# A change to a kernel

A Trainium2 kernel in raw Bass. Each change is traced through the code before it is run; then its result is given, and at the end why.

## The inputs

From the reference program:

~~~python
kernel_name = 'mk_gnn_preln_d2_gnn_r8_7b115a'
~~~

The reference program's inputs, by name, type and shape:

~~~text
x: float32 [12500, 128]
src: int32 [212500]
dst: int32 [212500]
edge_type_8: int32 [212500]
L0_gnn_W_rel: float32 [8, 128, 128]
L0_gnn_W_self: float32 [128, 128]
L0_gnn_b_conv: float32 [128]
L0_gnn_ln1_g: float32 [128]
L0_gnn_ln1_b: float32 [128]
L0_gnn_ln2_g: float32 [128]
L0_gnn_ln2_b: float32 [128]
L0_gnn_W1: float32 [128, 512]
L0_gnn_b1: float32 [512]
L0_gnn_W2: float32 [512, 128]
L0_gnn_b2: float32 [128]
L1_gnn_coeffs_t: float32 [3]
L1_gnn_lin_weight: float32 [3, 128, 128]
L1_gnn_lin_bias: float32 [3, 128]
L1_gnn_att_src: float32 [3, 1, 4, 32]
L1_gnn_att_dst: float32 [3, 1, 4, 32]
~~~

## The kernel

This version passes the check below. Parts that the changes do not touch are left out, as marked.

~~~python
import concourse.bass as bass
import numpy as np
from concourse import mybir
from contextlib import ExitStack
P = 128
N, E, D, R, H = 12500, 212500, 128, 8, 512
HEADS, HC = 4, 32
BLOCKS = -(-N // P)
TAIL_ROWS = N - (BLOCKS - 1) * P
CHUNKS = 16
GROUP = CHUNKS * P
GROUPS = -(-E // GROUP)
# ... lines 13 to 15 left out
WIDE = 14
ROUNDS = BLOCKS // WIDE
TURNS = 2
FIRST_TURN = 2
EARLY = 6
STORES = 4
STORE_W = STORES * R * D
XT = D + HEADS
HD = HC + 1
# ... lines 25 to 42 left out
assert AHEAD - 1 == (MAIN - 3) // SLOTS - LAG and (BLOCKS + SHIFT) % QUAD == 0 and BLOCKS % WIDE == 0 and FIRST_TURN + -(-CHUNKS // TURNS) <= WIDE and EARLY < WIDE - 4 and BLOCKS % BATCH == 0 and GROUPS % SLOTS == 0 and BLOCKS % 2 == 0 and (MAIN - 3) % SLOTS == 0
# ... lines 44 to 54 left out
class Chain:
    def __init__(self, eng, sem, base=0):
        self.eng, self.sem, self.base, self.n = eng, sem, base, 0
    def step(self, ins):
        self.beside(ins)
        self.wait()
    def beside(self, ins):
        self.n += 1
        ins.then_inc(self.sem, 1)
# ... lines 64 to 85 left out
        self.sem = sem
# ... lines 87 to 113 left out
def build(nc, x, src, dst, typ, W_rel, W_self, b_conv, g1, b1n, g2, b2n, W1, b1, W2, b2,
# ... lines 115 to 120 left out
    with ctx:
        sb = lambda name, shape, dt=f32: ctx.enter_context(nc.sbuf_tensor(name, shape, dt))
        pb = lambda name, shape, dt=f32: ctx.enter_context(nc.psum_tensor(name, shape, dt))
        sem = lambda name: ctx.enter_context(nc.semaphore(name))
# ... lines 125 to 170 left out
        A, Y, X = (sb(name, [P, QUAD, D]) for name in ("A", "Y", "X"))
# ... lines 172 to 176 left out
        G = sb("G", [P, SLOTS, CHUNKS, XT])
        onehot = sb("onehot", [P, CHUNKS, P])
        M = sb("M", [P, CHUNKS, HEADS, HD])
# ... lines 180 to 182 left out
        Z = sb("Z", [P, 5, HEADS])
# ... lines 184 to 187 left out
        z = sb("z", [P, CHUNKS, HEADS])
        z2 = sb("z2", [P, CHUNKS, HEADS])
        place = sb("place", [P, 3])
        inv = sb("inv", [P, QUAD, HEADS])
        rel0 = sb("rel0", [P, CHUNKS])
        nkey = sb("nkey", [P, CHUNKS])
        fresh = sb("fresh", [P, CHUNKS])
        low1 = sb("low1", [P, CHUNKS])
        runs = sb("runs", [P, CHUNKS])
        away = sb("away", [P, CHUNKS])
        g_flat = G[:, :, :, :].rearrange("p s a b -> p (s a b)")
        o_flat = onehot[:, :, :].rearrange("p a b -> p (a b)")
        m_flat = M[:, :, :, :].rearrange("p c h k -> p (c h k)")
        edges2 = lambda flat: flat[:, 0:GROUPS * CHUNKS].rearrange("p (g c) -> p g c", c=CHUNKS)
        dst_flat, key_flat = o_flat[0:GROUPS, 0:GROUP], m_flat[0:GROUPS, 0:GROUP]
        dst_raw, src_raw = dst_flat.bitcast(i32), key_flat.bitcast(i32)
        typ_flat = g_flat[0:GROUPS, STORE_W + 4 * D:STORE_W + 4 * D + GROUP]
        typ_raw = typ_flat.bitcast(i32)
        by_chunk = lambda flat, c: flat.rearrange("g (p c) -> g c p", c=CHUNKS)[:, c, :]
        s_flat = agg[:, BLOCKS + 1:, :].rearrange("p b d -> p (b d)")
        linw = s_flat[:, 0:3 * D].rearrange("p (k d) -> p k d", k=3)
        wcomb = s_flat[:, 3 * D:4 * D]
        a8 = s_flat[:, 4 * D:5 * D + 2 * HEADS]
        small = s_flat[:, 5 * D + 2 * HEADS:5 * D + 2 * HEADS + 12]
        linb, atts, acomb, bcomb = small[:, 0:3], small[:, 3:9].rearrange("p (k b) -> p k b", k=2), small[:, 9:11], small[:, 11:12]
        turn = s_flat[:, 5 * D + 24:5 * D + 24 + GROUPS].bitcast(i32)
        xw = g_flat[:, 0:STORE_W].rearrange("p (s n) -> p s n", s=STORES)
        hs = g_flat[:, STORE_W:STORE_W + 2 * D].rearrange("p (s n) -> p s n", s=2)
        hT = g_flat[:, STORE_W + 2 * D:STORE_W + 4 * D].rearrange("p (s n) -> p s n", s=2)
        hid = w_all[:, 0:2 * H].rearrange("p (s n) -> p s n", s=2)
        xt_sbuf = w_all[:, 0:QUAD * XT].rearrange("p (j k) -> p j k", k=XT)
        tT = Y[:, :, :].rearrange("p j d -> p (j d)")
        w_self = w_all[:, R * D:]
        self_row = w_all[:, 0:H].rearrange("p (j d) -> p j d", j=QUAD)
        self_col = w_all[:, H:2 * H]
        agg_flat = agg[:, :, :].rearrange("p b d -> p (b d)")
        S = agg_flat[:, 0:(BLOCKS + 1) * XT].rearrange("p (b k) -> p b k", k=XT)
        w_flat = w_all[:, 0:2 * RUNS * P]
        miss = w_flat[:, 0:RUNS * P].bitcast(bf16).rearrange("p (s j d) -> p s j d", s=2, j=RUNS)
        hit = w_flat[:, RUNS * P:2 * RUNS * P].rearrange("p (j d) -> p j d", j=RUNS)
        prod = w1[:, :].rearrange("p (c q j) -> p c q j", c=CHUNKS, j=RUNS)
        w2_flat = w2[:, :, :].rearrange("p c d -> p (c d)")
        cand = w2_flat[:, 0:256].rearrange("p (j h c) -> p j h c", j=RUNS, h=HEADS)
        in_run = w2_flat[:, 256:384].rearrange("p (s j c) -> p s j c", s=2, j=RUNS)
        off_run = w2_flat[:, 384:512].rearrange("p (s j c) -> p s j c", s=2, j=RUNS)
        keyed = cand[:, :, 0, :]
        compact = m_flat[0:GROUPS, 0:GROUPS]
        e_flat = edge[:, :, :].rearrange("p c q -> p (c q)")
        first4, late, touch, order4 = (e_flat[0:GROUPS, k * QUADS:(k + 1) * QUADS] for k in (0, 1, 2, 4))
        compact4 = e_flat[0:QUADS, 3 * QUADS:4 * QUADS]
        ones = iota1[:, 0:1]
        quad = pb("quad", [P, 2048])
        banks = [quad[:, k * 512:k * 512 + 512] for k in range(4)] + [pb(f"bank{i}", [P, 512])[:, :] for i in range(4, 8)]
        pick_key = banks[5][:, RUNS * 2 * HEADS:RUNS * 2 * HEADS + 2 * CHUNKS].rearrange("p (k c) -> p k c", k=2)
        row_ps = banks[7][:, 0:3 * D].rearrange("p (k d) -> p k d", k=3)
        node_key = banks[7][:, 3 * D:3 * D + 2 * CHUNKS].rearrange("p (k c) -> p k c", k=2)
        rest_key = banks[7][:, 3 * D + 2 * CHUNKS:3 * D + 3 * CHUNKS]
        picks = [onehot[:, :, :], m_flat[:, 0:CHUNKS * P].rearrange("p (a b) -> p a b", b=P)]
        s_const, s_pool, s_load, s_edges, s_weights, s_rows, s_ident = (sem(n) for n in (
# ... lines 247 to 253 stand in the diff
        h_norm, h_ready, hT_ps, hT_sb, xw_ps, xwB_ps, xwA_sb, xwB_sb = (sem(n) for n in (
            "h_norm", "h_ready", "hT_ps", "hT_sb", "xw_ps", "xwB_ps", "xwA_sb", "xwB_sb"))
        s_store = [sem(f"s_store{k}") for k in range(STORES)]
        tables_ready = [sem("tables_ready0"), sem("tables_ready1")]
        idx_ready = [sem("idx_ready0"), sem("idx_ready1")]
        gathered = [[sem(f"gathered{k}_{i}") for i in range(SLOTS)] for k in range(2)]
        last_gathered = [sem(f"last_gathered{k}") for k in range(PARTS)]
        oh_ready, agg_done, c_group = (sem(n) for n in ("oh_ready", "agg_done", "c_group"))
        again_free, again_idx, again_gathered = sem("again_free"), sem("again_idx"), sem("again_gathered")
        again_oh, again_done, c_again = sem("again_oh"), sem("again_done"), sem("c_again")
        c_dense = sem("c_dense")
        agg_set, self_rows, self_t, self_sb, self_ps, self_done = (sem(n) for n in (
            "agg_set", "self_rows", "self_t", "self_sb", "self_ps", "self_done"))
        s_xt, s_mid, s_back, mid_ready, dense_over = (sem(n) for n in ("s_xt", "s_mid", "s_back", "mid_ready", "dense_over"))
        (input_done, y_read, norm2_done, norm3_done, affine_done, gelu_done, t_ps, t_sb, up_ps, up_sb,
         down_ps, xt_ps, xt_sb) = (sem(n) for n in (
             "input_done", "y_read", "norm2_done", "norm3_done", "affine_done", "gelu_done", "t_ps", "t_sb",
             "up_ps", "up_sb", "down_ps", "xt_ps", "xt_sb"))
        idx_turned, state_set, c_att, c_list, c_prep = (sem(n) for n in ("idx_turned", "state_set", "c_att", "c_list", "c_prep"))
        groups, listed = Attention(sem, "group"), Attention(sem, "listed")
        rest_free, rest_idx, rest_gathered = sem("rest_free"), sem("rest_idx"), sem("rest_gathered")
        fin_done, s_out, c_fin = sem("fin_done"), sem("s_out"), sem("c_fin")
        DST_BANKS = (3, 6, 4, 5)
        def turns_of(b):
            n = (b - FIRST_TURN) * TURNS
            return [k for k in range(n, n + TURNS) if 0 <= k < CHUNKS]
        dve_stop, pe_stop, sp_stop, pool_stop, act_stop = (Stops(sem(f"{n}_stop")) for n in ("dve", "pe", "sp", "pool", "act"))
        def load_block(eng, g):
            return eng.value_load(plan[0:1, bass.ds(g, 1), 0:1], min_val=0, max_val=BLOCKS - 1)
        def load_count(eng):
            return eng.value_load(count[0:1, 0:1], min_val=1, max_val=GROUPS)
        def load_rest(eng, i):
            ways = eng.value_load(rest[0:1, 2, bass.ds(i, 1)], min_val=1, max_val=BLOCKS * RUNS)
            passes = eng.value_load(rest[0:1, 3, bass.ds(i, 1)], min_val=0, max_val=GROUPS * BLOCKS * RUNS)
            return ways, passes
        def rest_block(i):
            return rest[0:1, 1, bass.ds(i, 1)]
        def load_redo(eng, i):
            return eng.value_load(redo[0:1, bass.ds(i, 1)], min_val=0, max_val=BLOCKS - QUAD)
        def load_late(eng, i):
            return eng.value_load(redo[0:1, bass.ds(i, 1)], min_val=0, max_val=first_of(AHEAD) - QUAD)
        def load_redo_count(eng):
            return eng.value_load(redo_count[0:1, 0:1], min_val=1, max_val=QUADS)
        def load_rest_group(eng, i):
            return eng.value_load(rest[0:1, 0, bass.ds(i, 1)], min_val=0, max_val=GROUPS - 1)
        def load_rows(eng, lo, hi, done):
            eng.dma_start(x_res[:, lo:hi, :], x[lo * P:hi * P, :].rearrange("(b p) d -> p b d", p=P)).then_inc(done, 16)
        def load_x(eng, q):
            lo, hi = q * BATCH, min((q + 1) * BATCH, BLOCKS - 1)
            eng.dma_start(x_res[:, lo:hi, :], x[lo * P:hi * P, :].rearrange("(b p) d -> p b d", p=P)).then_inc(s_x[lo // WIDE], 16)
        block = ctx.enter_context(nc.Block())
        @block.sync
        def _(sp):
            full = (GROUPS - 1) * GROUP
            load_rows(sp, 0, EARLY // 2, s_early)
            sp.dma_start(w_all[:, 0:R * D].rearrange("p (r e) -> p r e", r=R), W_rel.rearrange("r d e -> d r e")).then_inc(s_weights, 16)
            sp.dma_start(w_all[:, R * D:], W_self).then_inc(s_weights, 16)
            sp.dma_start(rows[:, 0, :], b_conv.rearrange("(o d) -> o d", o=1).to_broadcast([P, D])).then_inc(s_rows, 16)
            sp.wait_ge(s_edges_set, 3)
            sp.wait_ge(s_x[0], 16 * (WIDE // BATCH))
            for tile, arr in ((src_raw, src), (typ_raw, typ), (dst_raw, dst)):
# ... lines 315 to 371 left out
        def _(pool):
# ... lines 373 to 389 left out
            g.tensor_scalar(key_flat, src_raw, float(R), None, ALU.mult).then_inc(edges_ready, 1)
            g.tensor_copy(typ_flat, typ_raw).then_inc(edges_ready, 1)
            pool.wait_ge(edges_ready, 2)
            g.tensor_tensor(key_flat, key_flat, typ_flat, ALU.add).then_inc(edges_ready, 1)
            g.tensor_copy(dst_flat, dst_raw).then_inc(edges_ready, 1)
# ... lines 395 to 450 left out
            def att_gather(gr, s, first=False):
                pool.wait_ge(idx_ready[1], gr + 1)
                if not first:
                    pool.wait_ge(groups.msg_ready, (gr - SLOTS) * 3 + 3)
                    pool.wait_ge(groups.tail_ready, gr - SLOTS + 1)
                elif s == MAIN % SLOTS:
                    pool.wait_ge(rest_free, n + 1)
                pool_stop(pool)
                gather(xt_table, s, XT, gathered[1][s])
            for s in range(SLOTS):
                att_gather(s, s, True)
            for i in range(0, (MAIN - SLOTS) // SLOTS):
                for s in range(SLOTS):
                    att_gather(i * SLOTS + s + SLOTS, s)
            for gr in range((MAIN // SLOTS) * SLOTS, MAIN):
                att_gather(gr, gr % SLOTS)
        @block.scalar
        def _(act):
            a = nc.scalar
            load_rows(act, EARLY // 2, EARLY, s_early)
            load_rows(act, EARLY, WIDE - 4, s_x[0])
            load_rows(act, WIDE - 4, WIDE, s_x[0])
            for q in (2, 3):
                load_x(act, q)
            def load_ahead(i, j):
                q = (i + 2) * (WIDE // BATCH) + j // BATCH
                if j % BATCH == 2 and q < BATCHES:
                    if q == BATCHES - 1:
                        act.wait_ge(s_const, 1)
                    load_x(act, q)
                if j == WIDE - 1 and i + 3 == ROUNDS:
                    act.dma_start(x_res[0:TAIL_ROWS, BLOCKS - 1, :], x[(BLOCKS - 1) * P:N, :]).then_inc(s_x[ROUNDS - 1], 16)
            def load_weights(i, j):
                if (i, j) == (1, 0):
                    act.dma_start(w1[:, :], W1).then_inc(s_load, 16)
                if (i, j) == (1, 4):
                    act.dma_start(w2[:, :, :], W2.rearrange("(c p) d -> p c d", p=P)).then_inc(s_load, 16)
                if (i, j) == (1, 6):
                    act.wait_ge(s_const, 2)
                    act.dma_start(linw[:, :, :], lin_w.rearrange("b o i -> o b i")).then_inc(s_load, 16)
                for k, v in enumerate((g1, b1n, b2)):
                    if (i, j) == (2, 4 * k):
                        act.dma_start(rows[:, k + 1, :], v.rearrange("(o d) -> o d", o=1).to_broadcast([P, D])).then_inc(s_load, 16)
                if (i, j) == (3, 0):
                    act.dma_start(coef[:, :], coeffs.rearrange("(o d) -> o d", o=1).to_broadcast([P, 3])).then_inc(s_load, 16)
                with nc.allow_non_contiguous_dma("small columns"):
                    if (i, j) == (3, 4):
                        act.dma_start(cols[:, 0:1], g2.rearrange("(p o) -> p o", o=1)).then_inc(s_load, 16)
                    if (i, j) == (3, 6):
                        act.dma_start(cols[:, 1:2], b2n.rearrange("(p o) -> p o", o=1)).then_inc(s_load, 16)
                    if (i, j) == (4, 0):
                        act.dma_start(b1col[:, :], b1.rearrange("(c p) -> p c", p=P)).then_inc(s_load, 16)
                    if (i, j) == (4, 4):
                        act.dma_start(linb[:, :], lin_b.rearrange("b o -> o b")).then_inc(s_load, 16)
                    if (i, j) == (4, 6):
                        act.dma_start(atts[:, 0, :], att_src.rearrange("b q h c -> (q h c) b")).then_inc(s_load, 16)
                    if (i, j) == (4, 12):
                        act.dma_start(atts[:, 1, :], att_dst.rearrange("b q h c -> (q h c) b")).then_inc(s_load, 16)
            act.sem_inc(xwB_sb, 2)
# ... lines 510 to 519 stand in the diff
            act.wait_ge(s_rows, 16)
            act.wait_ge(early_norm, 1)
# ... lines 522 to 527 stand in the diff
                        act.wait_ge(h_norm, 1)
                    if j == WIDE - 2 and i + 1 < ROUNDS:
                        act.wait_ge(h_norm, i + 2)
                    evict_high(i * WIDE + j, j)
                    load_ahead(i, j)
                    load_weights(i, j)
                    if j == BATCH:
                        a.activation(agg[:, i * WIDE:(i + 1) * WIDE, :], rows[:, 0:1, :].to_broadcast([P, WIDE, D]), ACT.Copy).then_inc(agg_set, 1)
            def first_indices(k, slots):
                for s in slots:
                    a.copy(idx[:, s, :], idx_all[:, s, :]).then_inc(idx_ready[k], 1)
            def next_indices(k, gr, s, done):
                act.wait_ge(gathered[k][s], done)
                a.copy(idx[:, s, :], idx_all[:, bass.ds(gr + SLOTS, 1), :].rearrange("p a c -> p (a c)")).then_inc(idx_ready[k], 1)
            act.wait_ge(idx_set, 1)
            act.wait_ge(s_const, 5)
            first_indices(0, range(SLOTS))
            def again_index(i, free):
                group = load_rest_group(act, i)
                act.wait_ge(again_free, free)
                act_stop(act)
                a.copy(idx[:, AGAIN, :], idx_all[:, bass.ds(group, 1), :].rearrange("p a c -> p (a c)")).then_inc(again_idx, 1)
            def load_indices(gr):
                act.wait_ge(gathered[0][seat(gr)], 16 * CHUNKS * (use_of(gr) - 1))
                a.copy(idx[:, seat(gr), :], idx_all[:, gr, :]).then_inc(idx_ready[0], 1)
            act.wait_ge(s_plan, 2)
            n = load_count(act)
            act.wait_ge(gathered[0][AGAIN], 16 * CHUNKS)
            again_index(0, 1)
            for gr in range(SLOTS, 2 * SLOTS - 1):
                load_indices(gr)
            with act.Fori(0, n) as i:
                again_index(i + 1, i + 2)
            act.wait_ge(again_idx, n + 1)
            act_stop(act)
            for gr in range(2 * SLOTS - 1, (LAG + 1) * SLOTS):
                load_indices(gr)
            def row_of(tile, lo, j):
                return tile[:, bass.ds(lo + j, 1), :].rearrange("p a d -> p (a d)")
            def input_norm(n, lo):
                if not isinstance(n, int) or n:
                    act.wait_ge(xt_ps, n)
                act_stop(act)
                for j in range(QUAD):
                    a.activation(Y[:, j, :], row_of(x_res, lo, j), ACT.Relu,
                                 bias=shift_all[:, bass.ds(lo + j, 1)], scale=rstd_all[:, bass.ds(lo + j, 1)]).then_inc(input_done, 1)
            def first_gelu(n):
                act.wait_ge(affine_done, n + 1)
                a.activation(A[:, :, :], A[:, :, :], ACT.Gelu).then_inc(gelu_done, 1)
            def turned(n, k, func):
                act.wait_ge(t_ps, n * 2 + k + 1)
                act_stop(act)
                a.activation(tT, banks[0][:, :], func).then_inc(t_sb, 1)
            def forward(n):
                act.wait_ge(y_read, n + 1)
                turned(n, 0, ACT.Copy)
                if not isinstance(n, int) or n:
                    act.wait_ge(s_xt, n * 16)
                for c in range(H // P):
                    act.wait_ge(up_ps, n * (H // P) + c + 1)
                    a.activation(hid[:, c % 2, :], banks[1 + c % 2][:, :], ACT.Gelu, bias=b1col[:, c:c + 1]).then_inc(up_sb, 1)
            def self_scalar(m, count):
                for j in range(count):
                    a.activation(self_row[:, j, :], row_of(x_res, m * QUAD, j), ACT.Relu,
                                 bias=shift_all[:, bass.ds(m * QUAD + j, 1)], scale=rstd_all[:, bass.ds(m * QUAD + j, 1)]).then_inc(self_rows, 1)
                act.wait_ge(self_t, m + 1)
                a.copy(self_col[:, 0:count * P], banks[0][:, 0:count * P]).then_inc(self_sb, 1)
            def quad_scalar(n, lo, last, own):
                if not last:
                    load_indices(n * SLOTS + (LAG + 1) * SLOTS)
                if own:
                    if not isinstance(n, int) or n:
                        act.wait_ge(s_xt, n * 16)
                    self_scalar(n, QUAD)
                    if last:
                        self_scalar(n + 1, BLOCKS - AHEAD * QUAD)
                input_norm(n, lo)
                if not last:
# ... lines 606 to 623 left out
            def att_scalar(kind, n, k, s):
# ... lines 625 to 632 left out
                act_stop(act)
# ... lines 634 to 636 left out
                act_stop(act)
                for c in range(ACT_FROM, CHUNKS):
                    for hd in range(HEADS):
                        ins = a.activation(M[:, c, hd, 0:HC], G[:, s, c, hd * HC:(hd + 1) * HC], ACT.Copy, scale=M[:, c, hd, HC:HD])
                ins.then_inc(kind.tail_ready, 1)
            def listed_index(i, free):
                group = load_rest_group(act, i)
                act.wait_ge(rest_free, free)
                act_stop(act)
                a.copy(idx[:, MAIN % SLOTS, :], idx_all[:, bass.ds(group, 1), :].rearrange("p a c -> p (a c)")).then_inc(rest_idx, 1)
# ... lines 647 to 657 left out
            act_stop(act)
# ... lines 659 to 669 left out
        def _(dve):
# ... lines 671 to 687 left out
                dve.sem_inc(done, 1)
            def first_stats(c, lo, hi):
                for j in range(lo, hi - 1):
                    block_stats(0, j)
                c.step(v.bn_stats(stats[:, hi - 1, :], x_res[:, hi - 1, :]))
            def first_means(c, lo, hi):
                for j in range(lo, hi - 1):
                    v.bn_aggr(mv[:, j, :], stats[:, j, :])
                c.step(v.bn_aggr(mv[:, hi - 1, :], stats[:, hi - 1, :]))
            rs = wide_rstd[:, :]
            WIDE_STEPS = 3 + 4 + 4 * NEWTON + 2
            FIRST_STEPS = 1 + 2 * (2 + 4 + 4 * NEWTON + 2)
            c = ch
            c.beside(v.memset(wide_rstd[:, :], 0.0))
            dve.wait_ge(s_early, 32)
            dve_stop(dve)
            first_stats(c, 0, EARLY)
            first_means(c, 0, EARLY)
            rsqrt_head(c, 0, EARLY)
            for k in range(NEWTON):
                rsqrt_newton(c, 0, EARLY)
            norm_columns(c, 0, early_norm, 0, EARLY)
            dve.wait_ge(s_x[0], 32)
            dve_stop(dve)
            first_stats(c, EARLY, WIDE)
            def rest_stats(c, j):
                if j < 0:
                    first_means(c, EARLY, WIDE)
                    rsqrt_head(c, EARLY, WIDE)
                else:
                    rsqrt_newton(c, EARLY, WIDE)
                if j == NEWTON - 1:
                    norm_columns(c, 0, h_norm, EARLY, WIDE)
                    assert c.n == FIRST_STEPS, (c.n, FIRST_STEPS)
            def more_stats(i, j):
                base = i * WIDE_STEPS + FIRST_STEPS
                if j < 4:
                    lo, hi = (0, 4, 8, 12, WIDE)[j:j + 2]
                    if j == 0:
                        dve.wait_ge(s_x[i + 1], 16 * (WIDE // BATCH + (1 if i + 2 == ROUNDS else 0)))
                        dve_stop(dve)
                    for k in range(lo, hi - 1):
                        block_stats(i + 1, k)
                    ins = v.bn_stats(stats[:, hi - 1, :], x_res[:, bass.ds((i + 1) * WIDE + hi - 1, 1), :].rearrange("p a d -> p (a d)"))
                    if j == 3:
                        Chain(dve, c_dve, base).beside(ins)
                if j == 4:
                    dve.wait_ge(c_dve, base + 1)
                    dve_stop(dve)
                if j in (4, 5):
                    for k in range((j - 4) * (WIDE // 2), (j - 3) * (WIDE // 2)):
                        ins = v.bn_aggr(mv[:, k, :], stats[:, k, :])
                    Chain(dve, c_dve, base).beside(ins)
                if j == 6:
                    dve.wait_ge(c_dve, base + 3)
                    dve_stop(dve)
                    rsqrt_head(Chain(dve, c_dve, base + 3))
                if j in (7, 8, 9):
                    rsqrt_newton(Chain(dve, c_dve, base + 7 + 4 * (j - 7)))
                if j == 10:
# ... lines 748 to 761 stand in the diff
                v.tensor_copy(xw[:, b % STORES, 0:512], banks[1 + 3 * s][:, :]).then_inc(xwA_sb, 1)
            def low_round(i, j, turns, more, last):
                if not last:
                    turned(i * WIDE + j + 1, 1 - j % 2, turns)
                for k in more:
                    more_stats(i, k)
                evict_low(i * WIDE + j, j % 2)
            turned(0, 0, [])
            rest_stats(c, -1)
            for j in range(NEWTON):
                turned(j + 1, 1 - j % 2, [])
                rest_stats(c, j)
                evict_low(j, j % 2)
            FIRST_MORE = {NEWTON: (0, 1), NEWTON + 1: (2, 3)}
            for j in range(NEWTON, WIDE):
                low_round(0, j, [], FIRST_MORE.get(j, (j - 1,)), False)
            for i in range(1, ROUNDS - 1):
                for j in range(WIDE):
                    low_round(i, j, [], (j,), False)
            for j in range(WIDE):
                low_round(ROUNDS - 1, j, turns_of(j + 1), (), j == WIDE - 1)
            dve.wait_ge(s_pool, 10)
            ch = Chain(dve, c_plan)
            for q in range(CHUNKS // 4):
                dve.wait_ge(dst_ps, q + 1)
                dve_stop(dve)
                ch.beside(v.tensor_copy(dst16[:, :, :].rearrange("p g c -> p c g")[:, 4 * q:4 * q + 4, :],
                                        banks[DST_BANKS[q]][:, 0:4 * GROUPS].rearrange("p (c g) -> p c g", c=4)))
            ch.beside(v.tensor_reduce(spanc[:, 1:2], dst_flat, AX.X, ALU.max))
            ch.beside(v.tensor_reduce(spanc[:, 0:1], dst_flat[:, 0:LAST], AX.X, ALU.min))
            ch.beside(v.tensor_reduce(spanc[:, 4:5], dst_flat[:, LAST:], AX.X, ALU.min))
            ch.step(v.tensor_scalar(spanc[:, 5:6], iotap[0:GROUPS, :], float(GROUPS - 1), float(1 << 20), ALU.is_equal, ALU.mult))
            ch.step(v.tensor_tensor(spanc[:, 4:5], spanc[:, 4:5], spanc[:, 5:6], ALU.add))
            ch.step(v.tensor_tensor(spanc[:, 0:1], spanc[:, 0:1], spanc[:, 4:5], ALU.min))
            ch.step(v.tensor_tensor(spani[:, :], spanc[:, 1:2], spanc[:, 0:1], ALU.subtract))
            ch.step(v.tensor_scalar(spani[:, :], spani[:, :], 7, None, ALU.arith_shift_right))
            ch.step(v.tensor_scalar(spanc[:, 2:3], spani[:, :], 1.0, None, ALU.add))
            dve.sem_inc(s_setdve, 1)
            ch.step(v.tensor_copy(spani[:, :], spanc[:, 0:1]))
            ch.step(v.tensor_scalar(spani[:, :], spani[:, :], 7, None, ALU.arith_shift_right))
            ch.step(v.tensor_copy(spanc[:, 3:4], spani[:, :]))
            dve.wait_ge(s_setpe, 1)
            ch.step(v.tensor_copy(base_all[:, :], banks[1][:, 0:GROUPS]))
            ch.step(v.tensor_copy(turn, base_all[:, :]))
            ch.step(v.tensor_scalar(plan[:, :, 0], turn[0:1, :], 7, None, ALU.arith_shift_right))
            dve.sem_inc(s_plan, 1)
            ch.step(v.tensor_scalar(turn, turn, P - 1, None, ALU.bitwise_and))
            ch.beside(v.tensor_scalar(sel[:, 0, :], turn, iotap[:, :], None, ALU.is_le))
            ch.step(v.tensor_scalar(sel[:, 1, :], turn, iotap[:, :], None, ALU.is_gt))
            ch.step(v.tensor_scalar(pen[:, :, :], sel[:, :, :], 1.0, BIG, ALU.subtract, ALU.mult))
            c = Chain(dve, c_prep)
            step1, step2 = edges2(o_flat), edges2(m_flat)
            by_place = lambda tile: tile.rearrange("p g c -> p c g")
            run_place, dst_place = by_place(run_all[:, :, :]), by_place(dst16[:, :, :])
            fresh_place = o_flat[:, 0:CHUNKS * GROUPS].rearrange("p (c g) -> p c g", g=GROUPS)
            for q in range(CHUNKS // 4):
                lo = max(4 * q, 1)
                piece = banks[DST_BANKS[q]][:, 0:4 * GROUPS].rearrange("p (c g) -> p c g", c=4)
                c.beside(v.tensor_tensor(fresh_place[:, lo:4 * q + 4, :], piece[:, lo - 4 * q:, :], dst_place[:, lo - 1:4 * q + 3, :], ALU.not_equal))
# ... lines 821 to 1194 left out
                dve.sem_inc(rest_free, 1)
            c = Chain(dve, c_att)
            for gr in range(2):
                prepare(groups, c, row_of(nkey_all, gr), row_of(run_all, gr), gr % 2)
            scores(groups, c, 0, 0, (gathered[1][0], 16 * CHUNKS))
            assert c.n == START
            def finish(n, lo, tile, stored):
                f = S[:, bass.ds(lo, QUAD), :].rearrange("p b (h k) -> p b h k", h=HEADS)
                c = Chain(dve, c_fin, n * 3)
                if stored is not None:
                    dve.wait_ge(s_out, stored)
                dve_stop(dve)
                c.step(v.tensor_scalar(inv[:, :, :], f[:, :, :, HC:HD].rearrange("p b h o -> p b (h o)"), 1e-16, None, ALU.add))
                c.step(v.reciprocal(inv[:, :, :], inv[:, :, :]))
                c.step(v.tensor_tensor(tile[:, :, :].rearrange("p b (h k) -> p b h k", h=HEADS), f[:, :, :, 0:HC],
                                       inv[:, :, :].rearrange("p b (h o) -> p b h o", o=1).to_broadcast([P, QUAD, HEADS, HC]), ALU.mult))
                v.tensor_tensor(tile[:, :, :], tile[:, :, :], x_res[:, bass.ds(lo, QUAD), :], ALU.add).then_inc(fin_done, 1)
            def round_of(c, gr, s, k, first, last, landed, done=None):
                nodes(groups, c, gr, gr, first)
                if done is not None:
                    finish(done, first_of(done), A, done * 16 if not isinstance(done, int) or done else None)
                if landed:
                    scores(groups, c, (s + 1) % SLOTS, 1 - k, landed)
                edges(groups, c, gr, s, k, (lambda: merge(groups, c, gr - 1, gr - 1, last, 1 - k)) if last is not None else (lambda: None))
            first = load_block(dve, 0)
            c = at(0)
            round_of(c, 0, 0, 0, first, None, (gathered[1][1], 16 * CHUNKS))
            prepare(groups, c, row_of(nkey_all, 2), row_of(run_all, 2), 0)
            MISSED = STEPS["merge"]
            def four_rounds(i, done):
                last = load_block(dve, i * SLOTS)
                for s in range(SLOTS):
                    gr = i * SLOTS + s + 1
                    c = Chain(dve, c_att, gr * PASS + START - MISSED)
                    first = load_block(dve, gr)
                    round_of(c, gr, (s + 1) % SLOTS, (s + 1) % 2, first, last,
                             (gathered[1][(s + 2) % SLOTS], i * (16 * CHUNKS) + 16 * CHUNKS * (1 + (s + 2) // SLOTS)), done if s == 1 else None)
                    prepare(groups, c, row_of(nkey_all, gr + 2), row_of(run_all, gr + 2), (s + 1) % 2)
                    assert c.n == PASS
                    last = first
            for i in range(0, LAG):
                four_rounds(i, None)
            dve.wait_ge(s_back, 16 * -(-BLOCKS // (2 * WIDE)))
            four_rounds(LAG, 0)
            for i in range(LAG + 1, (MAIN - 3) // SLOTS):
                four_rounds(i, i - LAG)
            for gr in (MAIN - 2, MAIN - 1):
                c = Chain(dve, c_att, gr * PASS + START - MISSED - (STEPS["prep"] if gr == MAIN - 1 else 0))
                last, first = load_block(dve, gr - 1), load_block(dve, gr)
                round_of(c, gr, gr % SLOTS, gr % 2, first, last,
                         (gathered[1][(gr + 1) % SLOTS], 16 * CHUNKS * ((gr + 1) // SLOTS + 1)) if gr + 1 < MAIN else None,
                         AHEAD - 1 if gr == MAIN - 1 else None)
            merge(groups, c, MAIN - 1, MAIN - 1, first, (MAIN - 1) % 2)
            n = load_redo_count(dve)
            with dve.Fori(0, n) as i:
                finish(i + AHEAD, load_late(dve, i + 1), Y, i * 16 + 16 * AHEAD)
            finish(n + AHEAD, first_of(AHEAD), X, None)
        @block.tensor
        def _(pe):
            t = nc.tensor
            pe.wait_ge(s_ident, 2)
            pe.wait_ge(s_weights, 32)
            pe_stop(pe)
            def turn_rows(b, s, turns):
# ... lines 1259 to 1264 stand in the diff
                                ident[0:GROUPS, 0:GROUPS])
                t.transpose(banks[7 * s][:, 0:P], hs[:, s, :], ident[:, :]).then_inc(hT_ps, 1)
            def products(b, s):
                pe.wait_ge(hT_sb, b + 1)
                pe.wait_ge(xwA_sb, b + 1)
                pe.wait_ge(xwB_sb, b + 1)
                t.matmul(banks[2 + 3 * s][:, :], hT[:, s, :], w_all[:, 512:1024], start=True, stop=True).then_inc(xwB_ps, 1)
                t.matmul(banks[1 + 3 * s][:, :], hT[:, s, :], w_all[:, 0:512], start=True, stop=True).then_inc(xw_ps, 1)
            turn_rows(0, 0, [])
            with pe.Fori(0, ROUNDS - 1) as i:
                for j in range(WIDE):
                    turn_rows(i * WIDE + j + 1, (j + 1) % 2, [])
                    products(i * WIDE + j, j % 2)
            for j in range(WIDE):
                b = (ROUNDS - 1) * WIDE + j
                if j + 1 < WIDE:
                    turn_rows(b + 1, (j + 1) % 2, turns_of(j + 1))
                products(b, j % 2)
            for q in range(CHUNKS // 4):
                if q == 2:
                    pe.wait_ge(xwA_sb, BLOCKS + 2)
                    pe.wait_ge(xwB_sb, BLOCKS + 2)
                    pe_stop(pe)
                for c in range(4):
                    ins = t.transpose(banks[DST_BANKS[q]][:, c * GROUPS:(c + 1) * GROUPS], by_chunk(dst_flat, 4 * q + c), ident[0:GROUPS, 0:GROUPS])
                ins.then_inc(dst_ps, 1)
            ng = GROUPS
            pe.wait_ge(xwB_sb, BLOCKS + 2)
            pe.wait_ge(s_pool, 10)
            pe.wait_ge(s_setdve, 1)
            pe_stop(pe)
            t.matmul(banks[1][:, 0:GROUPS], spanc[:, 0:1].to_broadcast([GROUPS, P]), ident[0:GROUPS, 0:GROUPS], start=True, stop=True).then_inc(s_setpe, 1)
            pe.wait_ge(s_setdve, 2)
            t.matmul(banks[2][0:QUADS, 0:1], late, ones[0:ng, :], start=True, stop=True)
            t.transpose(banks[0][0:ng, 0:P], span[:, :], ident[:, :]).then_inc(s_setpe, 1)
            pe.wait_ge(s_setdve, 3)
            t.matmul(banks[0][0:QUADS, 8:9], later[0:QUADS, 0:QUADS], quad_col[:, 0:1], start=True, stop=True)
            t.matmul(banks[0][0:ng, 0:2], later[0:ng, 0:ng], spanc[:, 6:8], start=True, stop=True).then_inc(s_setpe, 1)
            pe.wait_ge(s_setdve, 4)
            for q, col in enumerate((10, 3, 5, 9)):
                t.matmul(banks[1][0:1, q * ng:(q + 1) * ng], spanc[:, col:col + 1], compact, start=True, stop=True)
            t.matmul(banks[2][0:1, 0:1], spanc[:, 6:7], ones[0:ng, :], start=True, stop=True)
            t.matmul(banks[2][0:1, 256:256 + QUADS], quad_col[:, 2:3], compact4, start=True, stop=True)
            t.matmul(banks[2][0:1, 300:301], quad_col[:, 0:1], ones[0:QUADS, :], start=True, stop=True)
            t.matmul(banks[2][:, 128:128 + ng], spanc[:, 4:5].to_broadcast([ng, P]), ident[0:ng, 0:ng], start=True, stop=True).then_inc(s_setpe, 1)
            def add_edges(n, s, k, landed, picked=oh_ready, summed=agg_done):
                pe.wait_ge(picked, n + 1)
                for c in range(CHUNKS):
                    if c % (CHUNKS // len(landed)) == 0:
                        pe.wait_ge(*landed[c * len(landed) // CHUNKS])
                        pe_stop(pe)
                    ins = t.matmul(banks[5 + k][:, 0:D], picks[k][:, c, :], G[:, s, c, 0:D], start=(c == 0), stop=(c == CHUNKS - 1))
                ins.then_inc(summed, 1)
            def add_listed():
                pe.wait_ge(s_plan, 2)
                n = load_count(pe)
                with pe.Fori(0, n) as i:
                    ways, passes = load_rest(pe, i)
                    with pe.Fori(0, ways) as u:
                        add_edges(passes + u, AGAIN, 1, [(again_gathered, i * (16 * CHUNKS) + 16 * CHUNKS)], picked=again_oh, summed=again_done)
            def add_group(g):
                landed = [(gathered[0][seat(g)], use_of(g) * (16 * CHUNKS))]
                if g == MAIN - 1:
                    landed = [(last_gathered[k], 16 * CHUNKS // PARTS) for k in range(PARTS)]
                add_edges(g, seat(g), g % 2, landed)
            for g in range(2):
                add_group(g)
            pe.wait_ge(s_setdve, 5)
            pe_stop(pe)
            t.matmul(banks[4][:, 0:XT + HEADS], wcomb, a8, start=True, stop=True)
            t.matmul(banks[4][:, XT + HEADS:2 * (XT + HEADS)], bcomb[:, 0:1].to_broadcast([P, P]), a8, start=True, stop=True)
            for c in range(H // P):
                ins = t.matmul(banks[4][:, 2 * (XT + HEADS) + c:2 * (XT + HEADS) + c + 1], w1[:, c * P:(c + 1) * P], cols[:, 1:2], start=True, stop=True)
            ins.then_inc(s_setpe, 1)
            pe.wait_ge(s_setdve, 6)
            for g in range(2, SLOTS):
                add_group(g)
            add_listed()
            for g in range(SLOTS, LAG * SLOTS):
                add_group(g)
            def flip(done, count):
                pe.wait_ge(done, count)
                pe_stop(pe)
                for j in range(QUAD):
                    ins = t.transpose(banks[0][:, j * P:(j + 1) * P], A[:, j, :], ident[:, :])
                ins.then_inc(t_ps, 1)
            def up(c):
                t.matmul(banks[1 + c % 2][:, :], w1[:, c * P:(c + 1) * P], tT, start=True, stop=True).then_inc(up_ps, 1)
            def down(n, c):
                pe.wait_ge(up_sb, n * (H // P) + c + 1)
                for j in range(QUAD):
                    ins = t.matmul(banks[3][:, j * D:(j + 1) * D], hid[:, c % 2, j * P:(j + 1) * P], w2[:, c, :],
                                   start=(c == 0 and j == 0), stop=(c == H // P - 1 and j == QUAD - 1))
                return ins
# ... lines 1359 to 1369 left out
            def project(n):
                flip(norm3_done, n * QUAD + QUAD)
                pe.wait_ge(t_sb, n * 2 + 2)
                for j in range(QUAD):
                    ins = t.matmul(banks[4 - j // 2][:, (j % 2) * (XT + HEADS):(j % 2 + 1) * (XT + HEADS)], tT[:, j * P:(j + 1) * P], wx[:, :],
                                   start=True, stop=True)
                ins.then_inc(xt_ps, 1)
            def self_tensor(m, count):
                pe.wait_ge(self_rows, m * QUAD + count)
                pe_stop(pe)
                for j in range(count):
                    ins = t.transpose(banks[0][:, j * P:(j + 1) * P], self_row[:, j, :], ident[:, :])
                ins.then_inc(self_t, 1)
                pe.wait_ge(self_sb, m + 1)
                pe_stop(pe)
                for j in range(count):
                    ins = t.matmul(banks[1][:, j * D:(j + 1) * D], self_col[:, j * P:(j + 1) * P], w_self, start=True, stop=True)
                ins.then_inc(self_ps, 1)
# ... lines 1388 to 1413 left out
            def maxima(kind, n, k):
# ... lines 1415 to 1420 left out
                for j in range(RUNS):
                    for hd in range(HEADS):
                        ins = t.matmul(banks[j][:, hd * P:(hd + 1) * P], top[:, j, hd:hd + 1].to_broadcast([P, P]), ident[:, :],
                                       start=False, stop=(hd == HEADS - 1))
                ins.then_inc(kind.max_ps, 1)
            def turn_miss(kind, n, k):
                for j in range(RUNS):
                    ins = t.transpose(banks[4][:, j * 64:j * 64 + 64].bitcast(bf16), miss[:, k, j, :], ident4[:, 0, :])
                ins.then_inc(kind.hit_ps, 1)
            def to_slots(kind, n):
# ... lines 1431 to 1433 left out
                for j in range(RUNS):
                    ins = t.matmul(banks[5][:, j * 2 * HEADS:(j + 1) * 2 * HEADS], hit[:, j, :], Z[:, 1:3, :].rearrange("p a h -> p (a h)"), start=True, stop=True)
                ins.then_inc(kind.node_ps, 1)
            def sums(kind, n):
# ... lines 1438 to 1440 left out
                for c in range(CHUNKS):
# ... lines 1442 to 1447 left out
                    ins = t.matmul(banks[6][:, 0:XT], onehot[:, c, :], M[:, c, :, :].rearrange("p h k -> p (h k)"), start=(c == 0), stop=(c == CHUNKS - 1))
                ins.then_inc(kind.sum_ps, 1)
# ... lines 1450 to 1491 left out
~~~

## The check

Each version is built for the chip and then run in the instruction-level simulator with its race detector on. The run must end, and the outputs must be finite and agree with the reference within bounds. A version can fail by a data race, a semaphore race, a deadlock, NaN or inf, wrong values, a read of memory that it has not written, or a refusal by the build. The simulator fills memory that was never written with NaN and refuses most reads of bytes that still belong to an earlier tile. The race detector takes semaphore waits and drains, with what follows from them, as order. Queue order serves between TensorE's matmuls and transposes, except in the row-tile case below; on another engine it does not order a compute instruction's write after an earlier compute instruction's read, whatever the distance. It also counts as data races, when nothing orders them, two engines on one PSUM bank and 32-partition quadrant, reads included; two matmuls from different row tiles of one tiling mode into one bank and quadrant; and two Pool instructions in which different Q7 cores both read or both write the same 16 partitions, the cores being counted from each operand's start partition. A wait on an engine's compute instruction covers its earlier compute instructions. Most reads of SBUF or PSUM bytes last written under another tensor's name are refused, padding included.

## Change 1, to the kernel above

~~~diff
--- before.py
+++ after.py
@@ -247,7 +247,7 @@
             "s_const", "s_pool", "s_load", "s_edges", "s_weights", "s_rows", "s_ident"))
         s_x = [sem(f"s_x{k}") for k in range(ROUNDS)]
         s_early, early_norm = sem("s_early"), sem("early_norm")
-        dst_ps = sem("dst_ps")
+        dst_ps, idx_turns = sem("dst_ps"), sem("idx_turns")
         edges_ready, idx_set = sem("edges_ready"), sem("idx_set")
         s_edges_set, s_setpe, s_setdve, s_plan = (sem(n) for n in ("s_edges_set", "s_setpe", "s_setdve", "s_plan"))
         c_dve, c_plan = sem("c_dve"), sem("c_plan")
@@ -510,10 +510,17 @@
             def norm(b, s):
                 a.activation(hs[:, s, :], x_res[:, bass.ds(b, 1), :].rearrange("p a d -> p (a d)"), ACT.Relu,
                              bias=shift_all[:, bass.ds(b, 1)], scale=rstd_all[:, bass.ds(b, 1)]).then_inc(h_ready, 1)
+            def turned_rows(b, s):
+                act.wait_ge(hT_ps, b + 1)
+                if b >= 2:
+                    act.wait_ge(xw_ps, b - 1)
+                act_stop(act)
+                a.copy(hT[:, s, :], banks[7 * s][:, 0:P]).then_inc(hT_sb, 1)
             def evict_high(b, j):
                 s = j % 2
-                act.wait_ge(hT_ps, b + 1)
                 norm(b + 2, s)
+                if b + 1 < BLOCKS:
+                    turned_rows(b + 1, 1 - s)
                 act.wait_ge(xwB_ps, b + 1)
                 act.wait_ge(s_store[b % STORES], b // STORES * 16 + 16)
                 a.copy(xw[:, b % STORES, 512:R * D], banks[2 + 3 * s][:, :]).then_inc(xwB_sb, 1)
@@ -522,6 +529,7 @@
             act.wait_ge(s_const, 4)
             for s in range(2):
                 norm(s, s)
+            turned_rows(0, 0)
             for i in range(ROUNDS):
                 for j in range(WIDE):
                     if (i, j) == (0, EARLY - 2):
@@ -748,14 +756,17 @@
                     norm_columns(Chain(dve, c_dve, base + 7 + 4 * NEWTON), i + 1, h_norm)
             dve.sem_inc(xwA_sb, 2)
             def turned(b, s, turns):
-                dve.wait_ge(hT_ps, b + 1)
+                if not turns:
+                    return
+                dve.wait_ge(hT_sb, b + 1)
                 dve_stop(dve)
                 for n, k in enumerate(turns):
                     piece = banks[7 * s][:, P + n * GROUPS:P + (n + 1) * GROUPS]
                     ins = v.tensor_copy(idx_all[:, 0:GROUPS, :].rearrange("p g c -> p c g")[:, k, :], piece)
                     if k == CHUNKS - 1:
                         ins.then_inc(idx_set, 1)
-                v.tensor_copy(hT[:, s, :], banks[7 * s][:, 0:P]).then_inc(hT_sb, 1)
+                    elif n == len(turns) - 1:
+                        ins.then_inc(idx_turns, 1)
             def evict_low(b, s):
                 dve.wait_ge(xw_ps, b + 1)
                 dve.wait_ge(s_store[b % STORES], b // STORES * 16 + 16)
@@ -1259,6 +1270,8 @@
                 pe.wait_ge(h_ready, b + 1)
                 if turns:
                     pe.wait_ge(edges_ready, 4)
+                    if turns[0] >= 2 * TURNS:
+                        pe.wait_ge(idx_turns, turns[0] // TURNS - 1)
                     pe_stop(pe)
                 for n, k in enumerate(turns):
                     t.transpose(banks[7 * s][:, P + n * GROUPS:P + (n + 1) * GROUPS], by_chunk(key_flat, k),
~~~

### Trace

1. The diff, hunk by hunk.
- Hunk 1: declares a new semaphore `idx_turns`.
- Hunk 2: adds `turned_rows` on ACT, which waits `hT_ps`, `xw_ps`, copies `banks[7*s][:, 0:P]` to `hT[:, s, :]` and increments `hT_sb`. `evict_high` loses `act.wait_ge(hT_ps, b + 1)` before `norm(b + 2, s)` and calls `turned_rows(b + 1, 1 - s)` after it.
- Hunk 3: `turned_rows(0, 0)` after `norm(0,0)` and `norm(1,1)`.
- Hunk 4: DVE `turned` returns when `turns` is empty, waits `hT_sb` instead of `hT_ps`, no longer copies `hT`, and increments `idx_turns`.
- Hunk 5: PE `turn_rows` waits `idx_turns` before the index transposes.

2. Numbers. BLOCKS = 98, ROUNDS = 7, GROUPS = 104. In the last round `turns_of(j+1)` serves block b = 85 + j. `turns_of(2)` = [0,1] at b = 86, and `turns_of(9)` = [14,15] at b = 93. Bank 0 is used for even b and bank 7 for odd b. The pieces end at column 128 + 2·104 = 336, inside 512.

3. Does the dropped wait expose `hs`? `norm(b+2, s)` overwrites `hs[:, s, :]`, which the PE transpose of block b reads; that transpose increments `hT_ps` to b+1.
- b = 0: `turned_rows(0, 0)` waited `hT_ps >= 1` earlier on ACT.
- b = 40: `evict_high(39)` called `turned_rows(40, 0)`, which waited `hT_ps >= 41`.
- b = 97: `evict_high(96)` waited `hT_ps >= 98`.
The wait still stands in front of every such norm. The earlier ACT write of `hs[:, s]` is covered too, since that transpose waited `h_ready >= b+1`.

4. ACT's write of `hT[:, s]` for block b against the matmuls of block b-2, which read that slot. `products` issues the `xwB_ps` matmul first and the `xw_ps` matmul second, so `xw_ps` reaches b-1 when `products(b-2)` finishes. A wait on the second matmul covers the first. For b = 2 the wait is `xw_ps >= 1`; for b = 97 it is `xw_ps >= 96`. Both match.
- For b = 0 and 1, `hT` is `g_flat[:, STORE_W + 2D : STORE_W + 4D]`, separate from `hs`, `xw` and `typ_flat` (which starts at STORE_W + 4D). No printed line touches it earlier.
- The reader `products(b)` waits `hT_sb >= b+1`. ACT increments once per block: 1 from hunk 3 plus 97 from b+1 = 1..97, total 98, as DVE did.

5. PE's write of bank 7s for block b against ACT's read for block b-2. PE order is turn(0), turn(1), prod(0), turn(2), prod(1). So prod(b-2) precedes turn(b) and waits `hT_sb >= b-1`, the copy of block b-2. That wait closes the overwrite. ACT's read for block b follows `hT_ps >= b+1`. PE meanwhile writes the other transpose bank or banks 1, 2, 4, 5.

6. ACT and DVE reading one bank. The Trainium skill's page "PSUM — Partial Sum Buffer" says two engines on one bank and quadrant collide even when both read.
- DVE's pieces of block b wait `hT_sb >= b+1`, so ACT's read of that bank is complete. This also orders them after PE's index transposes, which precede the `hT_ps` transpose that ACT waited on.
- ACT's next read of the bank is block b+2, after `hT_ps >= b+3`, which follows PE's writes of b+2; step 7 orders those after DVE.

7. PE's rewrite of the bank against DVE's piece copies two blocks earlier. DVE increments `idx_turns` on the second copy for [0,1] (value 1) through [12,13] (value 7). For [14,15], k = 15 increments `idx_set` instead, and k = 14 has n = 0, so nothing else fires.
- b = 88, turns [4,5]: waits 4//2 - 1 = 1, the copies of b = 86. Same bank 0.
- b = 90, turns [8,9]: waits 3, the copies of b = 88.
- b = 93, turns [14,15]: waits 6, the copies [10,11] of b = 91. Same bank 7.
- b = 86 and 87 have no earlier DVE pieces.

8. Blocks 94 and 95 have empty `turns`, so the `idx_turns` wait is skipped, yet PE transposes into bank 0 and bank 7, columns 0:128. DVE read bank 0 at b = 92 and bank 7 at b = 93. Different columns do not help, by the page of step 6. Does another wait order them?
- DVE last round, j = 7: `turned(92)` then `evict_low(91)`. Checking: `turned(i*WIDE + j + 1)` gives 84 + 7 + 1 = 92 with `turns_of(8)` = [12,13], then `evict_low(84 + 7 = 91)`.
- `xwA_sb` starts at 2, so `evict_low(91)` brings it to 94. `products(b)` waits `xwA_sb >= b+1`, so 94 is awaited first in prod(93).
- PE order: turn(93), prod(92), turn(94), prod(93). Before turn(94), PE has waited only `xwA_sb >= 93`, which is `evict_low(90)`, issued before `turned(92)`.
- Step 2 agrees: b = 84 + m carries `turns_of(m)`, so [12,13] is b = 92 and [14,15] is b = 93.

9. Other waits in front of turn(94).
- `h_ready >= 95` is `norm(94)` in `evict_high(92)`. ACT's earlier waits are `xwB_ps >= 92`, `xw_ps >= 91`, `hT_ps >= 93`, and `s_store[3] >= 91//4·16 + 16 = 368`. With the first use of a slot needing 16, that value stands for the store of block 87, too early. The store lines are left out.
- `hT_sb >= 93` in prod(92) is now ACT's copy. Before the change it was DVE's copy, issued after the pieces, which is what ordered them.
- `idx_turns >= 6` at turn(93) covers only b = 91. The value 7 is never awaited by PE.
- No chain puts DVE's reads of `banks[0][:, 128:336]` at b = 92 before PE's write of `banks[0][:, 0:128]` at b = 94, nor before ACT's read of it in `turned_rows(94, 0)`.

10. Block 95 has the same gap. Turn(95) follows prod(93), which waits `xwA_sb >= 94` = `evict_low(91)`. `turned(93)` is issued after that. PE does not wait `idx_set`, so bank 7 is unordered as well.

11. Deadlock? ACT's `turned_rows(b+1)` needs turn(b+1), which needs `norm(b+1)` (already issued), prod(b-1)'s waits, and `xw_ps >= b`. Prod(b-1) needs `hT_sb >= b` and `xwB_sb >= b`, both issued earlier on ACT. The `idx_turns` waits need `turned(b-2)`, which needs `hT_sb >= b-1`, available. At start `rest_stats` no longer waits on PE. No cycle forms.

12. Semaphores and legality. `hT_sb` has ACT as its only incrementer, and `idx_turns` has DVE. ScalarE may read PSUM and write SBUF in fp32. `b` is a Python int on ACT, so `b >= 2` builds. The body of `Stops` is left out; `act_stop` acts on ACT alone in the printed use and adds no DVE-to-PE edge there.

13. Weighing. The data bytes are ordered everywhere, so values hold. The fault is the bank-level pair of steps 8 to 10: DVE's piece copies at blocks 92 and 93 against PE's transposes at 94 and 95 in the same bank and quadrants, with no wait between them. The lack of order exists on every schedule. The risk to the forecast is a detector that flags bank conflicts only on actual overlap. The version should fail as a data race, first at turn(94) on bank 0.

Verdict before the run: it fails with a data race (chance of passing: 17 in 100).

### Result

The version failed with a data race.

~~~text
PsumBankConflict: PSUM bank conflict (core 0): PE WRITE(quad) and the earlier DVE READ(quad) both use PSUM bank 0, partitions 0-31, and nothing orders them: the earlier instruction is DVE instruction #446 and engine PE is only synchronized with DVE instructions through #444.
Prior Instruction I-17341 : DVE TensorCopy out=[dt.int32@idx_all_set+13:[[1728, 128], [16, 104]]] in=[dt.float32@quad_set+232:[[2048, 128], [1, 104]]]  update:S[idx_turns]++1
Current Instruction I-38889 :  PE Matmult wait:S[h_ready]>=95 out=[dt.float32@quad_set:[[2048, 128], [1, 128]]] in=[dt.float32@ident_set:[[128, 128], [1, 128]], dt.float32@G_set+4096:[[8448, 128], [1, 128]]] start_tensor_calc=True stop_tensor_calc=True is_transpose=True tile_size=(128, 128) tile_position=(0, 0)  update:S[hT_ps]++1
~~~

## Trying a fix

Steps 8 to 10 found this fault. PE's I-38889, waiting `h_ready` >= 95, is the transpose of block 94; DVE's #446, I-17341, is the k = 13 copy of block 92 at column 232. PE knows DVE only through #444. A repair must order both last piece pairs before turn(94) and turn(95); `idx_set`, raised after both, serves in one wait.

~~~diff
--- before.py
+++ after.py
@@ -1292,4 +1292,6 @@
                 b = (ROUNDS - 1) * WIDE + j
                 if j + 1 < WIDE:
+                    if j + 1 == FIRST_TURN + CHUNKS // TURNS:
+                        pe.wait_ge(idx_set, 1)
                     turn_rows(b + 1, (j + 1) % 2, turns_of(j + 1))
                 products(b, j % 2)
~~~

The wait stands before turn(94). `idx_set` rises on the k = 15 copy of block 93, so the copies of blocks 92 and 93 are finished before either bank is rewritten, and ACT's later reads follow PE. That copy needs turn(93), products(91) and earlier evictions, all issued by PE beforehand, so no cycle appears. Remaining risks are left-out code: another increment of `idx_set`, or a later hazard that the first error hid. Chance of passing: 87 in 100.

The patched version passed the check.

The run confirms that the wait before turn(94) orders these bank reuses for the detector; the patched version was not run on a chip. It cures the fault with real order, and the change stays whole. `idx_set` also makes block 94 on bank 0 wait for block 93's copies out of bank 7, so that overlap is given up. A wait for `idx_turns` >= 7 before turn(94), with the wait on `idx_set` moved to turn(95), would by the printed lines keep it; that version was not run. The try counts earlier evictions among what PE issues; they run on ACT and DVE, and the products that they wait for, through block 91, are what PE had issued.

## Why change 1 failed

The deciding rule is from the Trainium skill's page "PSUM — Partial Sum Buffer": two engines on one bank and quadrant collide even at disjoint columns. In the passing kernel DVE's `hT` copy followed the pieces and raised `hT_sb`, which `products(92)` awaited before block 94's transpose; the change moved that copy to ACT. On a chip an overlap would raise `PSUM_COLLISION` and could corrupt the indices read; whether the timing overlaps is not run.

The trace in hindsight. Steps 8 and 9 decided it: the skipped wait at block 94, `xwA_sb >= 93` as PE's last DVE edge, and the value 7 that PE did not await. The last clause of step 6, that step 7 orders PE's writes of block b+2 after DVE, is false for b = 92 and 93: step 7's waits cover only blocks that have `turns`. Step 11's remark that `rest_stats` no longer waits on PE holds only up to j = 0, since `evict_low(0)` waits `xw_ps` in front of `rest_stats(c, 1)`; its finding of no deadlock does not depend on it. Step 9's reading of the `s_store` value and step 12's remark on `act_stop` rested on left-out lines; the message shows that neither supplied the edge. Step 13's doubt about overlap-only detection is settled: the message cites missing order. Its inference that values hold because the data bytes are ordered is false for a chip, where a colliding read can return wrong data even at disjoint columns. Step 10's bank 7 gap was not reported, since the run stopped earlier; the patched version closes it with the same wait on `idx_set`, which stands before turn(94) and so before turn(95).

To carry over. When a PSUM evacuation moves to another engine, list the earlier accesses on the old engine that its semaphore increment also covered, and check that the replacement wait holds on every reuse of the bank, including the trips right after the conditional work ends.
